# Attention denominator accumulators: first-step write as a multiply by ones on VectorE and GpSimd, without the nop there, and with a wait in place of the nop in the LayerNorm statistics

A Trainium2 kernel in raw Bass, reviewed for correctness before it was run.

## The reference

~~~python
import numpy as np
import jax
import jax.numpy as jnp
def _softmax(x, axis=-1):
    return jax.nn.softmax(x, axis=axis)
def _gelu(x):
    return jax.nn.gelu(x, approximate=True)
def _silu(x):
    return jax.nn.silu(x)
def _sigmoid(x):
    return jax.nn.sigmoid(x)
def _layernorm(x, axis=-1, eps=1e-05):
    m = jnp.mean(x, axis=axis, keepdims=True)
    v = jnp.var(x, axis=axis, keepdims=True)
    return (x - m) / jnp.sqrt(v + eps)
def _scatter_add(tgt, idx, src, axis=0):
    return tgt.at[idx].add(src)
def _segment_sum(src, seg, n):
    return jax.ops.segment_sum(src, seg, n)
kernel_name = 'mk_lm_tower_d1_tok_ids1024_r4_73f45f'
def setup_inputs(seed: int=0):
    np.random.seed(seed)
    _w = jnp.asarray
    def _rec_inputs():
        import jax
        import jax.numpy as jnp
        _rk = jax.random.key(seed)
        x = jax.random.randint(jax.random.fold_in(_rk, 1), (1, 2048), 0, 12500, jnp.int32)
        return x
    x = _rec_inputs()
    def _L0_tok_setup():
        import jax, jax.numpy as jnp
        import numpy as np
        VOCAB = 12500
        EMBED_DIM = 256
        HALF = EMBED_DIM // 2
        BATCH, SEQ = (32, 512)
        key = jax.random.key(seed)
        ks = jax.random.split(key, 7)
        token_ids = jax.random.randint(ks[0], (BATCH, SEQ), 0, VOCAB)
        token_table = jax.random.normal(ks[1], (VOCAB, HALF), dtype=jnp.float32)
        op_table = jax.random.normal(ks[2], (10, HALF), dtype=jnp.float32)
        var_table = jax.random.normal(ks[3], (10, HALF), dtype=jnp.float32)
        const_table = jax.random.normal(ks[4], (10, HALF), dtype=jnp.float32)
        struct_table = jax.random.normal(ks[5], (10, HALF), dtype=jnp.float32)
        special_table = jax.random.normal(ks[6], (VOCAB - 40, HALF), dtype=jnp.float32)
        return {'token_ids': token_ids, 'token_table': token_table, 'op_table': op_table, 'var_table': var_table, 'const_table': const_table, 'struct_table': struct_table, 'special_table': special_table}
    _L0_tok_all = _L0_tok_setup()
    _L0_tok_in = {k: v for k, v in _L0_tok_all.items() if k in ('token_table', 'op_table', 'var_table', 'const_table', 'struct_table', 'special_table')}
    del _L0_tok_all
    def _L0_attn_setup():
        import jax, jax.numpy as jnp
        import numpy as np
        import math
        N_HEAD = 16
        HEAD_DIM = 64
        N_EMBD = 256
        EPS_RMS = 1e-05
        U_L2_EPS = 1e-06
        def _get_alibi_slopes(n_heads):
            def pow2(n):
                start = 2 ** (-2 ** (-(math.log2(n) - 3)))
                return [start * start ** i for i in range(n)]
            if math.log2(n_heads).is_integer():
                return pow2(n_heads)
            c = 2 ** math.floor(math.log2(n_heads))
            s = pow2(c)
            extra = _get_alibi_slopes(2 * c)
            return s + extra[0::2][:n_heads - c]
        def _rmsnorm(x, w):
            var = jnp.mean(jnp.square(x), axis=-1, keepdims=True)
            return x * jax.lax.rsqrt(var + EPS_RMS) * w
        key = jax.random.key(seed)
        ks = jax.random.split(key, 9)
        B, T = (2, 512)
        H, D, C = (N_HEAD, HEAD_DIM, N_EMBD)
        x = jax.random.normal(ks[0], (B, T, C), dtype=jnp.float32)
        sc = 1.0 / math.sqrt(C)
        Wq = jax.random.normal(ks[1], (C, H * D), dtype=jnp.float32) * sc
        Wk = jax.random.normal(ks[2], (C, H * D), dtype=jnp.float32) * sc
        Wv = jax.random.normal(ks[3], (C, H * D), dtype=jnp.float32) * sc
        Wproj = jax.random.normal(ks[4], (H * D, C), dtype=jnp.float32) * (0.5 / math.sqrt(C) / math.sqrt(12))
        q_rms_w = jnp.ones((D,), dtype=jnp.float32)
        k_rms_w = jnp.ones((D,), dtype=jnp.float32)
        omega = jnp.full((H,), math.log(math.expm1(1.0)), dtype=jnp.float32)
        u = jax.random.normal(ks[5], (H, D), dtype=jnp.float32) * (1.0 / math.sqrt(D))
        return {'x': x, 'Wq': Wq, 'Wk': Wk, 'Wv': Wv, 'Wproj': Wproj, 'q_rms_w': q_rms_w, 'k_rms_w': k_rms_w, 'omega': omega, 'u': u}
    _L0_attn_all = _L0_attn_setup()
    _L0_attn_in = {k: v for k, v in _L0_attn_all.items() if k in ('Wq', 'Wk', 'Wv', 'Wproj', 'q_rms_w', 'k_rms_w', 'omega', 'u')}
    del _L0_attn_all
    def _L0_ffn_setup():
        import jax, jax.numpy as jnp
        import numpy as np
        B, S, DIM = (4, 1024, 256)
        BASE_COUPLING = 0.1
        NUM_CYCLES = 3
        def _gelu(x):
            return jax.nn.gelu(x, approximate=False)
        def _coupling_net(h, w1, b1, w2, b2, w3, b3, w4, b4):
            h = _gelu(h @ w1 + b1)
            h = _gelu(h @ w2 + b2)
            h = _gelu(h @ w3 + b3)
            return jax.nn.sigmoid(h @ w4 + b4)
        def _global_net(h, w1, b1, w2, b2, w3, b3):
            h = _gelu(h @ w1 + b1)
            h = _gelu(h @ w2 + b2)
            return jax.nn.sigmoid(h @ w3 + b3)
        def _twist(x):
            o_r, o_i, p_r, p_i = jnp.split(x, 4, axis=-1)
            return jnp.concatenate([p_r, -p_i, -o_r, o_i], axis=-1)
        key = jax.random.key(seed)
        ks = jax.random.split(key, 9)
        d = DIM
        def w(k, fan_in, fan_out):
            return jax.random.normal(k, (fan_in, fan_out), dtype=jnp.float32) / np.sqrt(fan_in).astype(np.float32)
        inp = {'x': jax.random.normal(ks[0], (B, S, d), dtype=jnp.float32)}
        cn_dims = [(d, d), (d, d // 2), (d // 2, d // 4), (d // 4, 1)]
        for i, (a, b) in enumerate(cn_dims):
            inp[f'cn_w{i + 1}'] = w(ks[1 + i], a, b)
            inp[f'cn_b{i + 1}'] = jnp.zeros((b,), dtype=jnp.float32)
        gc_dims = [(d, d // 2), (d // 2, d // 4), (d // 4, 1)]
        for i, (a, b) in enumerate(gc_dims):
            inp[f'gc_w{i + 1}'] = w(ks[5 + i], a, b)
            inp[f'gc_b{i + 1}'] = jnp.zeros((b,), dtype=jnp.float32)
        inp['adaptive_range'] = jnp.full((1,), 0.2, dtype=jnp.float32)
        return inp
    _L0_ffn_all = _L0_ffn_setup()
    _L0_ffn_in = {k: v for k, v in _L0_ffn_all.items() if k in ('cn_w1', 'cn_b1', 'cn_w2', 'cn_b2', 'cn_w3', 'cn_b3', 'cn_w4', 'cn_b4', 'gc_w1', 'gc_b1', 'gc_w2', 'gc_b2', 'gc_w3', 'gc_b3', 'adaptive_range')}
    del _L0_ffn_all
    return {'x': x, 'L0_tok_token_table': _L0_tok_in['token_table'], 'L0_tok_op_table': _L0_tok_in['op_table'], 'L0_tok_var_table': _L0_tok_in['var_table'], 'L0_tok_const_table': _L0_tok_in['const_table'], 'L0_tok_struct_table': _L0_tok_in['struct_table'], 'L0_tok_special_table': _L0_tok_in['special_table'], 'L0_attn_Wq': _L0_attn_in['Wq'], 'L0_attn_Wk': _L0_attn_in['Wk'], 'L0_attn_Wv': _L0_attn_in['Wv'], 'L0_attn_Wproj': _L0_attn_in['Wproj'], 'L0_attn_q_rms_w': _L0_attn_in['q_rms_w'], 'L0_attn_k_rms_w': _L0_attn_in['k_rms_w'], 'L0_attn_omega': _L0_attn_in['omega'], 'L0_attn_u': _L0_attn_in['u'], 'L0_ffn_cn_w1': _L0_ffn_in['cn_w1'], 'L0_ffn_cn_b1': _L0_ffn_in['cn_b1'], 'L0_ffn_cn_w2': _L0_ffn_in['cn_w2'], 'L0_ffn_cn_b2': _L0_ffn_in['cn_b2'], 'L0_ffn_cn_w3': _L0_ffn_in['cn_w3'], 'L0_ffn_cn_b3': _L0_ffn_in['cn_b3'], 'L0_ffn_cn_w4': _L0_ffn_in['cn_w4'], 'L0_ffn_cn_b4': _L0_ffn_in['cn_b4'], 'L0_ffn_gc_w1': _L0_ffn_in['gc_w1'], 'L0_ffn_gc_b1': _L0_ffn_in['gc_b1'], 'L0_ffn_gc_w2': _L0_ffn_in['gc_w2'], 'L0_ffn_gc_b2': _L0_ffn_in['gc_b2'], 'L0_ffn_gc_w3': _L0_ffn_in['gc_w3'], 'L0_ffn_gc_b3': _L0_ffn_in['gc_b3'], 'L0_ffn_adaptive_range': _L0_ffn_in['adaptive_range']}
def reference(x, L0_tok_token_table, L0_tok_op_table, L0_tok_var_table, L0_tok_const_table, L0_tok_struct_table, L0_tok_special_table, L0_attn_Wq, L0_attn_Wk, L0_attn_Wv, L0_attn_Wproj, L0_attn_q_rms_w, L0_attn_k_rms_w, L0_attn_omega, L0_attn_u, L0_ffn_cn_w1, L0_ffn_cn_b1, L0_ffn_cn_w2, L0_ffn_cn_b2, L0_ffn_cn_w3, L0_ffn_cn_b3, L0_ffn_cn_w4, L0_ffn_cn_b4, L0_ffn_gc_w1, L0_ffn_gc_b1, L0_ffn_gc_w2, L0_ffn_gc_b2, L0_ffn_gc_w3, L0_ffn_gc_b3, L0_ffn_adaptive_range):
    import jax
    import jax.numpy as jnp
    def _L0_tok_ref(token_ids, token_table, op_table, var_table, const_table, struct_table, special_table):
        import jax, jax.numpy as jnp
        import numpy as np
        VOCAB = 12500
        EMBED_DIM = 256
        HALF = EMBED_DIM // 2
        BATCH, SEQ = (32, 512)
        token_embeds = token_table[token_ids]
        cat_table = jnp.concatenate([op_table, var_table, const_table, struct_table, special_table], axis=0)
        category_embeds = cat_table[token_ids]
        return jnp.concatenate([token_embeds, category_embeds], axis=-1)
    def _L0_attn_ref(x, Wq, Wk, Wv, Wproj, q_rms_w, k_rms_w, omega, u):
        import jax, jax.numpy as jnp
        import numpy as np
        import math
        N_HEAD = 16
        HEAD_DIM = 64
        N_EMBD = 256
        EPS_RMS = 1e-05
        U_L2_EPS = 1e-06
        def _get_alibi_slopes(n_heads):
            def pow2(n):
                start = 2 ** (-2 ** (-(math.log2(n) - 3)))
                return [start * start ** i for i in range(n)]
            if math.log2(n_heads).is_integer():
                return pow2(n_heads)
            c = 2 ** math.floor(math.log2(n_heads))
            s = pow2(c)
            extra = _get_alibi_slopes(2 * c)
            return s + extra[0::2][:n_heads - c]
        def _rmsnorm(x, w):
            var = jnp.mean(jnp.square(x), axis=-1, keepdims=True)
            return x * jax.lax.rsqrt(var + EPS_RMS) * w
        B, T, C = x.shape
        H, D = (N_HEAD, HEAD_DIM)
        q = (x @ Wq).reshape(B, T, H, D)
        k = (x @ Wk).reshape(B, T, H, D)
        v = (x @ Wv).reshape(B, T, H, D)
        q = _rmsnorm(q, q_rms_w)
        k = _rmsnorm(k, k_rms_w)
        slopes = jnp.asarray(_get_alibi_slopes(H), dtype=jnp.float32)
        omega_eff = jax.nn.softplus(omega) * slopes
        u_n = u / jnp.maximum(jnp.linalg.norm(u, axis=-1, keepdims=True), U_L2_EPS)
        gate_logits = jnp.einsum('bthd,hd->bht', k, u_n) / math.sqrt(D)
        gate = jax.nn.softplus(gate_logits)
        idx = jnp.arange(T)
        dist = jnp.maximum(idx[:, None] - idx[None, :], 0).astype(jnp.float32)
        bias = -dist[None, None] * omega_eff[None, :, None, None] * gate[:, :, None, :]
        causal = idx[:, None] >= idx[None, :]
        bias = jnp.where(causal[None, None], bias, -jnp.inf)
        scale = 1.0 / math.sqrt(D)
        scores = jnp.einsum('bihd,bjhd->bhij', q, k) * scale + bias
        attn = jax.nn.softmax(scores, axis=-1)
        y = jnp.einsum('bhij,bjhd->bihd', attn, v).reshape(B, T, H * D)
        return y @ Wproj
    def _L0_ffn_ref(x, cn_w1, cn_b1, cn_w2, cn_b2, cn_w3, cn_b3, cn_w4, cn_b4, gc_w1, gc_b1, gc_w2, gc_b2, gc_w3, gc_b3, adaptive_range):
        import jax, jax.numpy as jnp
        import numpy as np
        B, S, DIM = (4, 1024, 256)
        BASE_COUPLING = 0.1
        NUM_CYCLES = 3
        def _gelu(x):
            return jax.nn.gelu(x, approximate=False)
        def _coupling_net(h, w1, b1, w2, b2, w3, b3, w4, b4):
            h = _gelu(h @ w1 + b1)
            h = _gelu(h @ w2 + b2)
            h = _gelu(h @ w3 + b3)
            return jax.nn.sigmoid(h @ w4 + b4)
        def _global_net(h, w1, b1, w2, b2, w3, b3):
            h = _gelu(h @ w1 + b1)
            h = _gelu(h @ w2 + b2)
            return jax.nn.sigmoid(h @ w3 + b3)
        def _twist(x):
            o_r, o_i, p_r, p_i = jnp.split(x, 4, axis=-1)
            return jnp.concatenate([p_r, -p_i, -o_r, o_i], axis=-1)
        global_context = x.mean(axis=1, keepdims=True)
        gf = _global_net(global_context, gc_w1, gc_b1, gc_w2, gc_b2, gc_w3, gc_b3)
        out = x
        for _ in range(NUM_CYCLES):
            tf = _coupling_net(out, cn_w1, cn_b1, cn_w2, cn_b2, cn_w3, cn_b3, cn_w4, cn_b4)
            combined = 0.7 * gf + 0.3 * tf
            coupling = BASE_COUPLING + adaptive_range * (combined - 0.5) * 2.0
            out = out + coupling * _twist(out)
        return out
    h = _L0_tok_ref(x, L0_tok_token_table, L0_tok_op_table, L0_tok_var_table, L0_tok_const_table, L0_tok_struct_table, L0_tok_special_table)
    h = h + _L0_attn_ref(_layernorm(h, axis=-1), L0_attn_Wq, L0_attn_Wk, L0_attn_Wv, L0_attn_Wproj, L0_attn_q_rms_w, L0_attn_k_rms_w, L0_attn_omega, L0_attn_u)
    h = h + _L0_ffn_ref(_layernorm(h, axis=-1), L0_ffn_cn_w1, L0_ffn_cn_b1, L0_ffn_cn_w2, L0_ffn_cn_b2, L0_ffn_cn_w3, L0_ffn_cn_b3, L0_ffn_cn_w4, L0_ffn_cn_b4, L0_ffn_gc_w1, L0_ffn_gc_b1, L0_ffn_gc_w2, L0_ffn_gc_b2, L0_ffn_gc_w3, L0_ffn_gc_b3, L0_ffn_adaptive_range)
    return h
_drawn_inputs = setup_inputs
def setup_inputs(seed=0):
    import zlib
    import numpy as np
    out = dict(_drawn_inputs(seed))
    spreads = {'L0_attn_q_rms_w': (1.0, 0.6),
     'L0_attn_k_rms_w': (1.0, 0.6),
     'L0_attn_omega': (0.5413248538970947, 0.6),
     'L0_ffn_cn_b1': (0.0, 2.0),
     'L0_ffn_cn_b2': (0.0, 2.0),
     'L0_ffn_cn_b3': (0.0, 2.0),
     'L0_ffn_gc_b1': (0.0, 2.0),
     'L0_ffn_gc_b2': (0.0, 0.8)}
    factors = {'L0_tok_op_table': 2.766,
     'L0_attn_u': 36.077,
     'L0_ffn_cn_w1': 7.234,
     'L0_ffn_cn_w2': 7.492,
     'L0_ffn_cn_w3': 5.992,
     'L0_ffn_cn_w4': 6.901,
     'L0_ffn_gc_w1': 64.0,
     'L0_ffn_gc_w2': 64.0,
     'L0_ffn_gc_w3': 5.609}
    for name, (base, spread) in spreads.items():
        noise = np.random.default_rng([zlib.crc32(name.encode()), seed]).standard_normal(out[name].shape)
        drawn = base * np.exp(spread * noise) if base else spread * noise
        out[name] = jnp.asarray(drawn.astype(out[name].dtype))
    for name, factor in factors.items():
        out[name] = (out[name] * factor).astype(out[name].dtype)
    return out
~~~

## The kernel before

This version passed the check below.

Parts that the change does not touch are left out, as marked.

~~~python
import concourse.bass as bass
from concourse import mybir
from contextlib import ExitStack
F32 = mybir.dt.float32
F32R = mybir.dt.float32r
F16 = mybir.dt.float16
BF16 = mybir.dt.bfloat16
I32 = mybir.dt.int32
U32 = mybir.dt.uint32
ALU = mybir.AluOpType
ACT = mybir.ActivationFunctionType
AX = mybir.AxisListType
T = 2048
HALF = 128
C = 256
H = 16
D = 64
P = 128
NT = T // P
NP = H // 2
BLK = 512
NB = T // BLK
TPB = BLK // P
SMALL = 10
NSMALL = 4 * SMALL
CYCLES = 3
FF_LOADS = 16
EPS = 1e-5
U_EPS = 1e-6
NEG = -1e30
FAR = 1e6
NC = 5
MAX_ROW = P - 1
S_RING, MX_RING, P_RING = 3, 2, 10
def at_least(eng, sem, value):
    if isinstance(value, int) and value <= 0:
        return
    eng.wait_ge(sem, value)
def block_tiles(b):
    return TPB * (b + 1)
BIAS_AT = [sum(block_tiles(x) for x in range(b)) for b in range(NB)]
STEPS = [(b, j) for b in range(NB) for j in range(block_tiles(b))]
NSTEP = len(STEPS)
MAXES = [(b, q, hd, ch) for b in range(NB) for q in range(TPB) for hd in range(2) for ch in range(b + 1)]
NMAX = len(MAXES)
MAX_END = [sum(m[0] <= b for m in MAXES) for b in range(NB)]
LEAD = NMAX - 2 * (NSTEP // 2)
def tower(nc, x, tok_table, op_table, var_table, const_table, struct_table, special_table,
# ... lines 49 to 53 left out
    with ctx:
        def sb(name, shape, dt, where=ctx):
            return where.enter_context(nc.sbuf_tensor(name, shape, dt))
        def sem(name):
            return ctx.enter_context(nc.semaphore(name))
        small_d = nc.dram_tensor("small_d", [NSMALL, HALF], F32).ap()
        qT_d = nc.dram_tensor("qT_d", [H, P, T], F16).ap()
        kT_d = nc.dram_tensor("kT_d", [H, P, T], F16).ap()
        v_d = nc.dram_tensor("v_d", [T, H * D], F32).ap()
        c_d = nc.dram_tensor("c_d", [NC * H, T], F16).ap()
        E = sb("E", [P, NT, C], F32)
# ... lines 65 to 73 left out
        BT = sb("BT", [P, H, NSTEP], F32)
        A1 = sb("A1", [P, 2, 2, T], F16)
        B1 = sb("B1", [P, 2, T], F16)
        BM = sb("BM", [P, 2, T], F16)
# ... lines 78 to 98 left out
        XN = sb("XN", [P, 2, C], F32, pre)
        XH = sb("XH", [P, 2, 2, P], F32R, pre)
        XL = sb("XL", [P, 2, 2, P], F32R, pre)
        SQ = sb("SQ", [P, 2 * H, D], F32, pre)
# ... lines 103 to 105 left out
        QN = sb("QN", [P, H, D], F32, pre)
        KN = sb("KN", [P, H, D], F32, pre)
        KW = sb("KW", [P, H, D], F32, pre)
        QT = sb("QT", [P, 2, H, P], F16, pre)
        KT = sb("KT", [P, 2, H, P], F16, pre)
        VS = sb("VS", [P, 2, H * D], F32, pre)
        STQ = sb("STQ", [P, H, 2 * P], F16, pre)
        STK = sb("STK", [P, H, 2 * P], F16, pre)
        GL = sb("GL", [P, NT + 1, H], F32, pre)
# ... lines 115 to 119 left out
        CP = sb("CP", [P, NT, H, NC], F16, pre)
        jc = sb("jc", [P, NT, H], F32, pre)
        at_j = sb("at_j", [P, NT], F32, pre)
        CT = sb("CT", [NC * H, T], F16, pre)
        pre.close()
        OT = sb("OT", [P, NP, T], F32)
# ... lines 126 to 128 left out
        V = sb("V", [P, NT, P], F32, att)
        PB = sb("PB", [P, P_RING, BLK], F32, att)
        acc = sb("acc", [P, 2, 2, BLK], F32, att)
        lnr = sb("lnr", [P, BLK], F32, att)
        R = sb("R", [P, BLK], F32, att)
        bts = sb("bts", [P, 2, 2, NSTEP], F32, att)
# ... lines 135 to 137 left out
        mrow = sb("mrow", [2 * 2 * TPB, P], F16, att)
        ones = sb("ones", [P, D], F32, att)
        att.close()
        TT = sb("TT", [P, 2, T], F32)
# ... lines 142 to 147 left out
        gmean = sb("gmean", [P, 2], F32)
        h1 = sb("h1", [P, 2, BLK], F32)
        h2 = sb("h2", [P, BLK], F32)
        h3 = sb("h3", [P, BLK], F32)
        th = sb("th", [P, BLK], F32)
        cp = sb("cp", [P, BLK], F32)
        du = sb("du", [P, BLK], F32)
        dw = sb("dw", [P, BLK], F32)
        gv = sb("gv", [P, 4], F32)
        w1 = sb("w1", [P, 2, C], F32)
# ... lines 158 to 169 left out
        PS = ctx.enter_context(nc.psum_tensor("PS", [P, 8, 512], F32))
        def bank(n):
            return PS[:, n, :]
        QB, KB, VB = PS[:, 0:2, :], PS[:, 2:4, :], PS[:, 4:6, :]
        TA, TB = 6, 7
        ld_ids, ld_small, ld_small2, ld_small3, ld_small4 = (sem(n) for n in ("ld_ids", "ld_small", "ld_small2", "ld_small3", "ld_small4"))
        ld_w = [sem(f"ld_w{i}") for i in range(6)]
        ld_u, ld_wp = sem("ld_u"), sem("ld_wp")
        idx_ready = sem("idx_ready")
        tok_in, spec_in = sem("tok_in"), sem("spec_in")
        small_in = [sem("small_in0"), sem("small_in1")]
# ... lines 181 to 201 left out
        s_done, exp_done, pv_done = sem("s_done"), sem("exp_done"), sem("pv_done")
        sums = [sem("sums_a"), sem("sums_b")]
        mx_done, mx_read = sem("mx_done"), sem("mx_read")
        nm_ready, mrow_in = sem("nm_ready"), sem("mrow_in")
        misc_done, misc_read = sem("misc_done"), sem("misc_read")
        r_ready, o_done = sem("r_ready"), sem("o_done")
        ffz, ld_ff, ff_set = sem("ffz"), sem("ld_ff"), sem("ff_set")
        proj_done, h_added, bn2_ready, ln2_sqrt = sem("proj_done"), sem("h_added"), sem("bn2_ready"), sem("ln2_sqrt")
# ... lines 210 to 216 left out
        class Chain:
            def __init__(self, s):
                self.s, self.base, self.n = s, 0, 0
            def inc(self, ins):
                ins.then_inc(self.s, 1)
                self.n += 1
            def wait(self, eng):
                eng.wait_ge(self.s, self.base + self.n)
        def tiles(eng, step, per_chain=None, chain=None):
            for t in range(2):
                step(t, t, 0)
            if chain is not None:
                base = chain.base + chain.n
                start = chain.n
                chain.n = 0
            with eng.Fori(1, NT // 2 - 1) as n:
                if chain is not None:
                    chain.base = (n - 1) * (2 * per_chain) + base
# ... lines 235 to 247 left out
        MISC = 7
        PER_BODY = 2 * NSTEP
        T_AT = {4: (2,), 20: (3,), 32: (0, 1)}
        BLOCK_END = [BIAS_AT[b] + block_tiles(b) for b in range(NB)]
        MISC_USES = []
        for k in range(PER_BODY):
            par, s_ = divmod(k, NSTEP)
            for b in range(NB):
                if (BLOCK_END[b] + 3) == s_:
                    MISC_USES.append((k, "sums", par, b))
            if s_ == 3 and par == 1:
                MISC_USES.append((k, "sums", 0, NB - 1))
            if s_ - 1 in T_AT:
                MISC_USES.append((k, "row", par, T_AT[s_ - 1]))
        MISC_USES.append((PER_BODY, "sums", 1, NB - 1))
        NMISC = len(MISC_USES)
        def misc_at(k):
            return [(i, *use[1:]) for i, use in enumerate(MISC_USES) if use[0] == k]
        def row_index(par, blocks):
            return next(i for i, use in enumerate(MISC_USES) if use[1:] == ("row", par, blocks))
        def sums_index(par, b):
            return next(i for i, use in enumerate(MISC_USES) if use[1:] == ("sums", par, b))
        def max_units(k):
            par, s_ = divmod(k, NSTEP)
            for j in range(2):
                m = LEAD + 2 * s_ + j
                yield NMAX * par + m, (par + m // NMAX) % 2, m % NMAX
        BLOCK_STARTS = [0] + MAX_END[:-1]
        def max_shape(m):
            b, qt, hd, c = MAXES[m]
            return b, qt, hd, c, (P * (qt + 1) if c == b else BLK)
        block = ctx.enter_context(nc.Block())
        def add_up(e, eng, iv, k, hd):
            par, s_ = divmod(k, NSTEP)
            b, j = STEPS[s_]
            c0 = P * max(j - TPB * b, 0)
            done = iv * PER_BODY + k
            src = PB[:, (2 * k + hd) % P_RING, c0:]
            dst = acc[:, b % 2, hd, c0:]
            e.wait_ge(exp_done, done * 2 + hd + 1)
            if j == 0:
                if (par, b) not in ((0, 0), (0, 1)):
                    two_ago = (par, b - 2) if b >= 2 else (par - 1, b + 2)
                    e.wait_ge(misc_done, iv * NMISC + sums_index(*two_ago) + 2)
                    e.nop()
                eng.tensor_copy(dst, src).then_inc(sums[hd], 1)
            else:
                e.wait_ge(sums[hd], done)
                eng.tensor_tensor(dst, dst, src, ALU.add).then_inc(sums[hd], 1)
        @block.sync
        def _(sp_):
            e = sp_
            e.dma_start(ids[:, :], x.rearrange("o (t p) -> p (o t)", p=P), allow_slow_non_contiguous=True).then_inc(ld_ids, 16)
            for i, (tab, s) in enumerate(((op_table, ld_small), (var_table, ld_small2), (const_table, ld_small3), (struct_table, ld_small4))):
                e.dma_start(small_d[SMALL * i:SMALL * (i + 1), :], tab).then_inc(s, 16)
            e.dma_start(ub[:, :, :].rearrange("p h d -> p (h d)"),
                        u.rearrange("h d -> (h d)").rearrange("(o n) -> o n", o=1).broadcast_to([P, H * D])).then_inc(ld_u, 16)
            for dst, src in ((qwb, q_w), (kwb, k_w), (GL[:, NT, :], omega)):
                n = src.shape[0]
                dst = dst[:, :] if dst is qwb or dst is kwb else dst
                e.dma_start(dst, src.rearrange("(o n) -> o n", o=1).broadcast_to([P, n])).then_inc(ld_u, 16)
            n = 0
            for m, w in enumerate((wq, wk, wv)):
                for half in range(2):
                    if n >= 2:
                        e.wait_ge(w_split, n - 1)
                    e.dma_start(wst[:, n % 2, :], w[P * half:P * (half + 1), :]).then_inc(ld_w[n], 16)
                    n += 1
            e.dma_start(wp[:, :, :], wproj.rearrange("(a p) n -> p a n", p=P)).then_inc(ld_wp, 16)
            def store(t, r, n):
                at_least(e, v_copied, t + 1)
                e.dma_start(v_d[bass.ds(t * P, P), :], VS[:, r, :]).then_inc(v_stored[r], 16)
                if r == 0 and not (isinstance(t, int) and t == 0):
                    stage(n - 1)
            def stage(n):
                e.wait_ge(stq_filled, n * 4 + 4)
                e.dma_start(qT_d[:, :, bass.ds(n * (2 * P), 2 * P)].rearrange("h r t -> r h t"), STQ[:, :, :]).then_inc(q_stored, 16)
                e.wait_ge(stk_filled, n * 4 + 4)
                e.dma_start(kT_d[:, :, bass.ds(n * (2 * P), 2 * P)].rearrange("h r t -> r h t"), STK[:, :, :]).then_inc(k_stored, 16)
            tiles(e, store)
            stage(NT // 2 - 1)
            e.wait_ge(ct_copied, 2)
            e.dma_start(c_d, CT[:, :]).then_inc(c_stored, 16)
            e.wait_ge(c_stored, 16)
            for r in range(2):
# ... lines 333 to 337 left out
            def chunk(c):
                return slice(BLK * c, BLK * (c + 1))
            def load_a1(q, r):
                e.dma_start(A1[0:D, r, :, :], kT_d[bass.ds(q * 2, 2), 0:D, :].rearrange("h r t -> r h t")).then_inc(ld_a1[r], 16)
                e.dma_start(A1[D:D + NC, r, :, :], c_d.rearrange("(h k) t -> k h t", k=NC)[:, bass.ds(q * 2, 2), :]).then_inc(ld_a1[r], 16)
            def high_queries(dst, q, c, s):
                e.dma_start(dst[0:D, :, chunk(c)], qT_d[bass.ds(q * 2, 2), D:P, chunk(c)].rearrange("h r t -> r h t")).then_inc(s, 16)
            def load_b(q, c):
                high_queries(B1, q, c, ld_b[c])
# ... lines 347 to 395 left out
            e.wait_ge(mrow_in, 64 + 128 * NP)
            e.wait_ge(o_done, 2 + NB * NP)
            e.nop().then_inc(att_over, 1)
            e.wait_ge(ffz, 5)
            loads = [(w1[:, :, :], cn_w1.rearrange("(a p) n -> p a n", p=P)), (w2[:, :, :], cn_w2.rearrange("(a p) n -> p a n", p=P)),
                     (w3[:, 0:D], cn_w3), (w4c[0:D, :], cn_w4), (gw1[:, :, :], gc_w1.rearrange("(a p) n -> p a n", p=P)),
                     (gw2[:, 0:D], gc_w2), (gw3c[0:D, :], gc_w3)]
            for i, (b_, n) in enumerate(((cn_b1[0:P], P), (cn_b1[P:C], P), (cn_b2, P), (cn_b3, D), (cn_b4, 0), (gc_b1, P), (gc_b2, D), (gc_b3, 0), (ada, 0))):
                src = b_.rearrange("(p o) -> p o", o=1) if n else b_.rearrange("(o n) -> o n", o=1).broadcast_to([P, 1])
                loads.append((bias[0:(n or P), i:i + 1], src))
            assert len(loads) == FF_LOADS
            for dst, src in loads:
                e.dma_start(dst, src).then_inc(ld_ff, 16)
            for b in range(NB):
                e.wait_ge(out_sum, 2 * (b + 1))
                e.dma_start(out[BLK * b:BLK * (b + 1), :].rearrange("(t p) c -> p t c", p=P), E[:, TPB * b:TPB * (b + 1), :]).then_inc(out_stored, 16)
            e.wait_ge(out_stored, 16 * NB)
        @block.gpsimd
        def _(e):
            g = nc.gpsimd
            ch = Chain(pl)
            e.wait_ge(ld_ids, 16)
            e.wait_ge(idx_ready, 1)
            for s in (ld_small, ld_small2, ld_small3, ld_small4):
                e.wait_ge(s, 16)
# ... lines 421 to 451 left out
                            base=0, pattern=[[1, P]], channel_multiplier=-1).then_inc(consts, 1)
            g.affine_select(out=mask_m[:, :], in_=mask_m[:, :], compare_op=ALU.is_ge, fill=NEG,
                            base=0, pattern=[[-1, P]], channel_multiplier=1).then_inc(consts, 1)
            for h in range(H):
                g.memset(slope[:, h:h + 1], 2.0 ** (-0.5 * (h + 1))).then_inc(consts, 1)
            for b in range(NB):
                n = block_tiles(b)
                g.iota(off_i[:, BIAS_AT[b]:BIAS_AT[b] + n], pattern=[[P, n]], base=-BLK * b, channel_multiplier=1).then_inc(consts, 1)
            for t in range(NT):
                if t + 4 < NT:
                    gather(t + 4)
                e.wait_ge(kn_ready, t + 1)
                g.tensor_tensor(KW[:, :, :], KN[:, :, :],
                                wqk[:, :].rearrange("p (o d) -> p o d", o=1).broadcast_to([P, H, D]), ALU.mult).then_inc(kw_ready, 1)
                if t + 4 < NT:
                    gather_small(t + 4)
                if t >= 10:
                    e.wait_ge(kw_ready, t + 1)
                if t == 10:
                    g.memset(A1[96:P, :, :, :], 8.0).then_inc(rows_set, 1)
                    e.wait_ge(rows_set, 1)
                if t == 11:
                    g.memset(A1[D:MAX_ROW, :, :, :], 0.0).then_inc(rows_set, 1)
                    e.wait_ge(rows_set, 2)
                if t == 12:
                    g.memset(B1[D:P, :, :], 0.0).then_inc(rows_set, 1)
                    e.wait_ge(rows_set, 3)
                if t == 13:
                    g.memset(BM[D:P, :, :], 0.0).then_inc(rows_set, 1)
                    e.wait_ge(rows_set, 4)
                if t == 14:
                    g.iota(B1[D:D + 3, :, :], pattern=[[0, 2 * NB], [1, BLK]], base=0, channel_multiplier=0,
                           allow_small_or_imprecise_dtypes=True).then_inc(rows_set, 1)
                    g.memset(BM[D:D + NC, :, :], 64.0).then_inc(rows_set, 1)
                    e.wait_ge(rows_set, 6)
                if t == 15:
                    g.iota(BM[D:D + 3, :, :], pattern=[[0, 2], [1, T]], base=0, channel_multiplier=0,
                           allow_small_or_imprecise_dtypes=True).then_inc(rows_set, 1)
                    e.wait_ge(rows_set, 7)
            with e.Fori(0, NP // 2) as iv:
                for k in range(PER_BODY):
                    add_up(e, g, iv, k, 1)
            e.wait_ge(att_over, 1)
            for z in (w3, w4, gw2, gw3, bias):
                g.memset(z[:, :], 0.0).then_inc(ffz, 1)
            g.memset(sgn[:, :], 1.0).then_inc(ffz, 1)
            e.wait_ge(ffz, 6)
            g.memset(sgn[D:P, :], -1.0).then_inc(ffz, 1)
            def update(n, b):
                e.wait_ge(dw_ready, n + 1)
                sl = slice(BLK * b, BLK * (b + 1))
                g.tensor_tensor(TT[:, 1, sl], TT[:, 1, sl], dw[:, :], ALU.subtract).then_inc(t1_new, 1)
            with e.Fori(0, CYCLES) as cyc:
                for b in range(NB):
                    update(cyc * NB + b, b)
        NCONST = 3 + 2 + H + NB
        @block.scalar
        def _(e):
            a = nc.scalar
            for n in range(6):
                e.wait_ge(ld_w[n], 16)
                a.activation(wh[:, n % 2, n // 2, :], wst[:, n % 2, :], ACT.Copy).then_inc(wh_ready, 1)
                if n == 1:
                    e.wait_ge(consts, 3)
                    for t in range(2):
                        e.wait_ge(bn_ready, t + 1)
                        a.activation(ls[:, t, :], mv[:, t, 1:2], ACT.Sqrt, bias=eps_t[:, 0:1]).then_inc(ln_sqrt, 1)
                    e.wait_ge(u_sq, 1)
                    a.activation(un[:, :], un[:, :], ACT.Sqrt).then_inc(u_norm, 1)
            e.wait_ge(xt_done, 1)
            a.activation(XH[:, 0, :, :].rearrange("p a n -> p (a n)"), bank(TB)[:, 0:C], ACT.Copy).then_inc(xh_ready, 1)
            def evac_q(t, r, n):
                for k, tb in enumerate((TA, TB)):
                    e.wait_ge(trq_done, t * 2 + k + 1)
                    if k == 0 and r == 0:
                        at_least(e, q_stored, n * 16)
                    a.activation(STQ[:, 8 * k:8 * k + 8, P * r:P * (r + 1)],
                                 bank(tb).bitcast(F16).rearrange("p (h n) -> p h n", n=P), ACT.Copy).then_inc(stq_filled, 1)
            def step(t, r, n):
# ... lines 531 to 568 left out
            with e.Fori(0, NP // 2) as iv:
                for k in range(PER_BODY):
# ... lines 571 to 577 left out
                    for hd in range(2):
                        unit = 2 * k + hd
                        e.wait_ge(s_done, iv * (2 * PER_BODY) + unit + 1)
                        if unit >= P_RING:
                            e.wait_ge(pv_done, iv * PER_BODY + (unit - P_RING) // 2 + 1)
                            e.wait_ge(sums[hd], iv * PER_BODY + (unit - P_RING) // 2 + 1)
                        a.activation(PB[:, unit % P_RING, c0:], s_bank(unit)[:, c0:], ACT.Exp,
                                     bias=bts[:, par, hd, s_:s_ + 1], scale=0.125).then_inc(exp_done, 1)
                    for i, kind, upar, what in misc_at(k) + (misc_at(PER_BODY) if k == PER_BODY - 1 else []):
# ... lines 587 to 590 left out
                        else:
                            e.wait_ge(misc_done, iv * NMISC + i + 2)
                            a.activation(lnr[:, :], bank(MISC), ACT.Ln).then_inc(misc_read, 1)
                            e.wait_ge(misc_read, iv * NMISC + i + 2)
                            e.wait_ge(o_done, iv * (2 * NB) + NB * upar + what + 2)
                            a.activation(R[:, :], lnr[:, :], ACT.Exp, scale=-1.0).then_inc(r_ready, 1)
            def transposed(t):
# ... lines 598 to 642 left out
        def _(e):
            pe = nc.tensor
            def xt(t_plus, r, tb, dvk):
# ... lines 646 to 649 left out
                last.then_inc(xt_done, 1)
            def project(dst, m, r, done, free, t):
                at_least(e, free, t)
                for ck in range(2):
                    k = 0
                    for half in range(2):
                        for xs, ws in ((XH, wh), (XH, wl), (XL, wh)):
                            last = pe.matmul(dst[:, ck, :], xs[:, r, half, :], ws[:, half, m, 512 * ck:512 * (ck + 1)],
                                             start=k == 0, stop=k == 5)
                            k += 1
# ... lines 660 to 708 left out
            def max_unit(m, r):
                b, qt, hd, c, n = max_shape(m)
                dst = mx_bank(m)[:, 0:n]
                q0 = BLK * b + P * qt
                last = pe.matmul(dst, BM[:, hd, q0:q0 + P], A1[:, r, hd, BLK * c:BLK * c + n], start=True, stop=c != b)
                if c == b:
                    last = pe.matmul(dst[:, P * qt:], identb[:, :], mask_m[:, :], start=False, stop=True)
                last.then_inc(mx_done, 1)
            def transpose_rows(n):
# ... lines 718 to 728 left out
            with e.Fori(0, NP // 2) as iv:
                def pv(k):
# ... lines 731 to 734 left out
                    if j == 0:
                        e.wait_ge(o_done, q * NB + b + 1)
                    if j >= TPB * b and j % TPB == 0:
                        e.wait_ge(ld_v[b], q * 16 + 16)
# ... lines 739 to 744 left out
                def misc(k):
                    for i, kind, upar, what in misc_at(k):
# ... lines 747 to 750 left out
                        else:
                            for hd in range(2):
                                e.wait_ge(sums[hd], iv * PER_BODY + NSTEP * upar + BLOCK_END[what])
                                last = pe.matmul(bank(MISC)[D * hd:D * (hd + 1), :], ones[:, :], acc[:, what % 2, hd, :], start=True, stop=True)
                            last.then_inc(misc_done, 1)
                for k in range(PER_BODY):
# ... lines 757 to 766 left out
                    for hd in range(2):
                        unit = 2 * k + hd
                        if unit >= S_RING:
                            e.wait_ge(exp_done, iv * (2 * PER_BODY) + unit - S_RING + 1)
                        dst = s_bank(unit)[:, c0:]
                        keys, queries = slice(P * j, P * (j + 1)), slice(BLK * b + c0, BLK * (b + 1))
                        pe.matmul(dst, A1[:, par, hd, keys], B1[:, hd, queries], start=True, stop=False)
                        if j >= TPB * b:
                            pe.matmul(dst[:, 0:P], identb[:, :], mask_s[:, :], start=False, stop=False)
                        pe.matmul(dst, A2[:, hd, keys], B2[:, hd, queries], start=False, stop=True).then_inc(s_done, 1)
                        at, mpar, m = units[hd]
                        if m == 0:
# ... lines 779 to 814 left out
            def layer1(n, b):
# ... lines 816 to 818 left out
                for out_half in range(2):
                    at_least(e, a_done[0], n * 2 - 1 + out_half)
                    for half in range(2):
                        last = pe.matmul(bank(out_half), w1[:, half, P * out_half:P * (out_half + 1)], TT[:, half, BLK * b:BLK * (b + 1)],
                                         start=half == 0, stop=half == 1)
                    last.then_inc(l_done[0], 1)
# ... lines 825 to 845 left out
                        for half in range(2):
                            last = pe.transpose(bank(6 + pr % 2)[:, C * i + P * half:C * i + P * (half + 1)], TT[:, half, P * t:P * (t + 1)], ident[:, :])
                    last.then_inc(out_t, 1)
            e.wait_ge(tt_copied, 2 * NT)
            for n in range(NB):
                for late, layer in ((3, layer4), (2, layer3), (1, layer2), (0, layer1)):
                    if n >= late:
                        layer(n - late, n - late)
            with e.Fori(1, CYCLES) as cyc:
                for b in range(NB):
                    for late, layer in ((3, layer4), (2, layer3), (1, layer2), (0, layer1)):
                        layer(cyc * NB + (b - late), (b - late) % NB)
            for n in range(CYCLES * NB, CYCLES * NB + 3):
                for late, layer in ((3, layer4), (2, layer3), (1, layer2)):
                    if n - late < CYCLES * NB:
                        layer(n - late, (n - late) % NB)
                stream_back(n - CYCLES * NB)
            stream_back(NB - 1)
        @block.vector
        def _(e):
            v = nc.vector
            ch = Chain(dv)
            e.wait_ge(ld_ids, 16)
            ch.inc(v.tensor_scalar(far[:, :], ids[:, :], float(NSMALL), FAR, ALU.is_lt, ALU.mult))
            ch.wait(e)
            v.scalar_tensor_tensor(spec_ids[:, :], ids[:, :], -float(NSMALL), far[:, :], ALU.add, ALU.add).then_inc(idx_ready, 1)
            e.wait_ge(ld_u, 64)
            ch.inc(v.tensor_tensor(tmp[:, :, :], ub[:, :, :], ub[:, :, :], ALU.mult))
            ch.wait(e)
            v.tensor_reduce(un[:, :], tmp[:, :, :], AX.X, ALU.add).then_inc(u_sq, 1)
            v.tensor_tensor(wqk[:, :], qwb[:, :], kwb[:, :], ALU.mult)
            ch.inc(v.tensor_tensor(ub[:, :, :], ub[:, :, :], kwb[:, :].rearrange("p (o d) -> p o d", o=1).broadcast_to([P, H, D]), ALU.mult))
            def stats(t, r, n):
                e.wait_ge(tok_in, t * 16 + 16)
                e.wait_ge(spec_in, t * 16 + 16)
                e.wait_ge(small_in[r], n * 16 + 16)
                tile = E[:, bass.ds(t, 1), :].rearrange("p o c -> p (o c)")
                ch.inc(v.bn_stats(bn6[:, r, :], tile))
                ch.wait(e)
                e.nop()
                v.bn_aggr(mv[:, r, :], bn6[:, r, :]).then_inc(bn_ready, 1)
            def norm(t, r):
                e.wait_ge(ln_sqrt, t + 1)
                ch.inc(v.reciprocal(lr[:, r, :], ls[:, r, :]))
                ch.wait(e)
                at_least(e, xt_done, t - 1)
                tile = E[:, bass.ds(t, 1), :].rearrange("p o c -> p (o c)")
                v.tensor_scalar(XN[:, r, :], tile, mv[:, r, 0:1], lr[:, r, 0:1], ALU.subtract, ALU.mult).then_inc(xn_ready, 1)
            def split_w(n):
                e.wait_ge(wh_ready, n + 1)
                v.tensor_tensor(wl[:, n % 2, n // 2, :], wst[:, n % 2, :], wh[:, n % 2, n // 2, :].bitcast(F32), ALU.subtract).then_inc(w_split, 1)
            split_w(0)
            split_w(1)
            stats(0, 0, 0)
            stats(1, 1, 0)
            norm(0, 0)
            norm(1, 1)
            e.wait_ge(u_norm, 1)
            ch.inc(v.tensor_scalar(un[:, :], un[:, :], U_EPS, float(D) ** 0.5, ALU.max, ALU.mult))
            ch.wait(e)
            ch.inc(v.reciprocal(un[:, :], un[:, :]))
            for half in range(2):
                e.wait_ge(ld_w[2 + half], 16)
                ch.wait(e)
                ch.inc(v.tensor_tensor(tmp[:, :, :], wst[:, half, :].rearrange("p (h d) -> p h d", d=D), ub[:, :, :], ALU.mult))
                ch.wait(e)
                ch.inc(v.tensor_reduce(wgf[:, half, :], tmp[:, :, :], AX.X, ALU.add))
                ch.wait(e)
                ch.inc(v.tensor_tensor(wgf[:, half, :], wgf[:, half, :], un[:, :], ALU.mult))
                split_w(2 + half)
            ch.wait(e)
            ch.inc(v.tensor_copy(wgh[:, :, :], wgf[:, :, :]))
            ch.wait(e)
            v.tensor_tensor(wgl[:, :, :], wgf[:, :, :], wgh[:, :, :].bitcast(F32), ALU.subtract).then_inc(w_split, 1)
            split_w(4)
            split_w(5)
            def xt_low(t_plus, r, tb):
                e.wait_ge(xh_ready, t_plus)
                v.tensor_tensor(XL[:, r, :, :].rearrange("p a n -> p (a n)"), bank(tb)[:, 0:C],
# ... lines 925 to 933 left out
            def step(t, r, n):
# ... lines 935 to 942 left out
                ch.wait(e)
                for dst, src, k, s in ((QN, QB, 0, qn_ready), (KN, KB, 1, kn_ready)):
                    v.tensor_tensor(dst[:, :, :], src.rearrange("p a (h d) -> p (a h) d", d=D),
                                    rr[:, H * k:H * (k + 1)].rearrange("p (h o) -> p h o", o=1).broadcast_to([P, H, D]), ALU.mult).then_inc(s, 1)
                if not last:
                    xt_low(t + 2, 1 - r, TA)
# ... lines 949 to 952 left out
                e.wait_ge(g_done, t + 1)
                v.tensor_tensor(GL[:, bass.ds(t, 1), :].rearrange("p o h -> p (o h)"), bank(TB)[:, 0:H], rr[:, H:2 * H], ALU.mult).then_inc(gl_ready, 1)
                if not first:
                    evac_k(t - 1, 1 - r, n - 1 if r == 0 else n)
# ... lines 957 to 960 left out
            e.wait_ge(gl_ready, NT)
            ch.inc(v.tensor_scalar(na[:, :, :], GL[:, :, :], -1.0, None, ALU.mult))
            ch.wait(e)
            v.tensor_tensor(na[:, :, :], na[:, :, :], GL[:, :, :], ALU.min).then_inc(sp_neg, 1)
# ... lines 965 to 969 left out
            e.wait_ge(consts, NCONST)
            ch.inc(v.tensor_tensor(cw[:, :], sp[:, NT, :], slope[:, :], ALU.mult))
            ch.inc(v.tensor_copy(off[:, :], off_i[:, :]))
            ch.wait(e)
            ch.inc(v.tensor_tensor(cc[:, :, :], sp[:, 0:NT, :], cw[:, :].rearrange("p (o h) -> p o h", o=1).broadcast_to([P, NT, H]), ALU.mult))
            ch.wait(e)
            ch.inc(v.tensor_scalar(rest[:, :, :], cc[:, :, :], -8.0, None, ALU.mult))
            ch.inc(v.tensor_scalar(at_j[:, :], off[:, BIAS_AT[NB - 1]:], float(BLK * (NB - 1)), 0.125, ALU.add, ALU.mult))
            ch.wait(e)
            ch.inc(v.tensor_tensor(jc[:, :, :], cc[:, :, :], at_j[:, :].rearrange("p (t o) -> p t o", o=1).broadcast_to([P, NT, H]), ALU.mult))
            for whole, k, end in ((rest, 0, False), (rest, 1, False), (rest, 2, True), (jc, 3, False), (jc, 4, True)):
                ch.wait(e)
# ... lines 982 to 987 left out
            for b in range(NB):
                n, o = block_tiles(b), BIAS_AT[b]
                v.tensor_tensor(BT[:, :, o:o + n], cc[:, 0:n, :].rearrange("p t h -> p h t"),
                                off[:, o:o + n].rearrange("p (o n) -> p o n", o=1).broadcast_to([P, H, n]), ALU.mult).then_inc(bt_ready, 1)
            e.wait_ge(k_stored, 16 * (NT // 2))
            e.wait_ge(v_stored[1], 16 * (NT // 2))
            e.wait_ge(c_stored, 16)
            v.memset(ones[:, :], 1.0).then_inc(o_done, 2)
            def max_read(m, r, count):
                b, qt, hd, c, n = max_shape(m)
                e.wait_ge(mx_done, count)
                v.tensor_reduce(mxp[:, r, b, 2 * qt + hd, c:c + 1], mx_bank(m)[:, 0:n], AX.X, ALU.max).then_inc(mx_read, 1)
            def negate(r, blocks, reads, links):
# ... lines 1001 to 1004 left out
                for i in range(len(blocks)):
                    ins = v.tensor_scalar(nm[:, i, :, :].rearrange("p h t -> p t h"), nmf[:, i, :, :], -0.125, None, ALU.mult)
                ins.then_inc(nm_ready, 1)
            for m in range(LEAD):
# ... lines 1009 to 1011 left out
            with e.Fori(0, NP // 2) as iv:
                def output(upar, b):
                    q = iv * 2 + upar
                    e.wait_ge(r_ready, q * NB + b + 1)
                    v.tensor_tensor(OT[:, bass.ds(q, 1), BLK * b:BLK * (b + 1)].rearrange("p o t -> p (o t)"), o_bank(b), R[:, :], ALU.mult).then_inc(o_done, 1)
                for k in range(PER_BODY):
                    par, s_ = divmod(k, NSTEP)
# ... lines 1019 to 1028 left out
                    for i, kind, upar, what in misc_at(k - 1):
                        if kind == "sums":
                            output(upar, what)
                add_up(e, v, iv, PER_BODY - 1, 0)
                output(1, NB - 1)
            fd = Chain(ff_dve)
            def norm2(t):
# ... lines 1036 to 1038 left out
                at_least(e, x2t_done, t - 1)
                v.tensor_scalar(X2[:, t % 2, :], E[:, t, :], mvb[:, t % 2, 0:1], lrb[:, t % 2, :], ALU.subtract, ALU.mult).then_inc(x2_ready, 1)
            for t in range(NT):
                e.wait_ge(proj_done, t + 1)
# ... lines 1043 to 1051 left out
            e.wait_ge(ffz, 7)
            for dst, src in ((w4, w4c), (gw3, gw3c)):
                v.tensor_copy(dst[0:D, :], src[0:D, :].broadcast_to([D, P])).then_inc(ff_set, 1)
            v.tensor_scalar(halfb[:, 0:1], bias[:, 4:5], 0.5, None, ALU.mult).then_inc(ff_set, 1)
            v.tensor_scalar(halfb[:, 1:2], bias[:, 7:8], 0.5, None, ALU.mult).then_inc(ff_set, 1)
            e.wait_ge(tt_copied, 2 * NT)
            fd.inc(v.tensor_reduce(gmean[:, :], gm[:, :, :], AX.X, ALU.add))
            fd.wait(e)
            v.tensor_scalar(gmean[:, :], gmean[:, :], 1.0 / T, None, ALU.mult).then_inc(gmean_ready, 1)
            fd.inc(v.tensor_scalar(cpl[:, 0:1], bias[:, 8:9], sgn[:, 0:1], 0.3, ALU.mult, ALU.mult))
            e.wait_ge(g_act, 3)
# ... lines 1063 to 1066 left out
            def update(n, b):
                sl = slice(BLK * b, BLK * (b + 1))
                e.wait_ge(a_done[3], n + 1)
                at_least(e, dw_ready, n)
                v.tensor_scalar(cp[:, :], th[:, :], cpl[:, 0:1], cpl[:, 1:2], ALU.mult, ALU.add).then_inc(cp_made, 1)
                e.wait_ge(cp_made, n + 1)
                v.tensor_tensor(du[:, :], cp[:, :], TT[:, 1, sl], ALU.mult).then_inc(du_ready, 1)
                at_least(e, t1_new, n)
                v.tensor_tensor(dw[:, :], cp[:, :], TT[:, 0, sl], ALU.mult).then_inc(dw_ready, 1)
                e.wait_ge(du_ready, n + 1)
                v.tensor_tensor(TT[:, 0, sl], TT[:, 0, sl], du[:, :], ALU.add).then_inc(t0_new, 1)
# ... lines 1078 to 1090 left out
_INS = ["x", "L0_tok_token_table", "L0_tok_op_table", "L0_tok_var_table", "L0_tok_const_table", "L0_tok_struct_table", "L0_tok_special_table",
# ... lines 1092 to 1094 left out
def kernel(**inputs):
# ... lines 1096 to 1101 left out
    for name in _INS:
        a = _np.ascontiguousarray(inputs[name])
        arrays[f"in_{name}_dram"] = a
        args.append(nc.dram_tensor(f"in_{name}_dram", a.shape, _mybir.dt.from_np(a.dtype), kind="ExternalInput").ap())
    args.append(nc.dram_tensor("out_0_dram", (T, C), F32, kind="ExternalOutput").ap())
# ... lines 1107 to 1110 left out
~~~

## The change

Each 512-query block of attention sums its exponentials into `acc`, head 0 on VectorE and head 1 on GpSimd. The first key tile of a block now starts the sum with `tensor_tensor(dst, src, ones..., ALU.mult)`, the same instruction kind as the later adds, directly behind its waits and without a nop. GpSimd waits once for the `ones` memset before its loop. In the LayerNorm statistics, a wait on the long-completed `idx_ready` replaces the nop between the `bn_stats` wait and `bn_aggr`.

~~~diff
--- before.py
+++ after.py
@@ -288,10 +288,9 @@
             if j == 0:
                 if (par, b) not in ((0, 0), (0, 1)):
                     two_ago = (par, b - 2) if b >= 2 else (par - 1, b + 2)
                     e.wait_ge(misc_done, iv * NMISC + sums_index(*two_ago) + 2)
-                    e.nop()
-                eng.tensor_copy(dst, src).then_inc(sums[hd], 1)
+                eng.tensor_tensor(dst, src, ones[:, 0:1].broadcast_to([P, BLK]), ALU.mult).then_inc(sums[hd], 1)
             else:
                 e.wait_ge(sums[hd], done)
                 eng.tensor_tensor(dst, dst, src, ALU.add).then_inc(sums[hd], 1)
         @block.sync
@@ -487,8 +486,9 @@
                 if t == 15:
                     g.iota(BM[D:D + 3, :, :], pattern=[[0, 2], [1, T]], base=0, channel_multiplier=0,
                            allow_small_or_imprecise_dtypes=True).then_inc(rows_set, 1)
                     e.wait_ge(rows_set, 7)
+            e.wait_ge(o_done, 2)
             with e.Fori(0, NP // 2) as iv:
                 for k in range(PER_BODY):
                     add_up(e, g, iv, k, 1)
             e.wait_ge(att_over, 1)
@@ -881,9 +881,9 @@
                 e.wait_ge(small_in[r], n * 16 + 16)
                 tile = E[:, bass.ds(t, 1), :].rearrange("p o c -> p (o c)")
                 ch.inc(v.bn_stats(bn6[:, r, :], tile))
                 ch.wait(e)
-                e.nop()
+                e.wait_ge(idx_ready, 1)
                 v.bn_aggr(mv[:, r, :], bn6[:, r, :]).then_inc(bn_ready, 1)
             def norm(t, r):
                 e.wait_ge(ln_sqrt, t + 1)
                 ch.inc(v.reciprocal(lr[:, r, :], ls[:, r, :]))
~~~

## The check

The check is the build for the chip, then a run in the instruction-level simulator with its race detector on. The run must end, and the outputs must be finite and agree with the reference within bounds. The ways it can end:

A. it passes
B. a data race: two accesses to the same memory (SBUF, PSUM or DRAM) that nothing orders, a PSUM bank conflict among them
C. a semaphore race: a wait that different increments can meet, or an increment or clear that is not ordered with a wait and can change what the wait sees
D. deadlock or hang: instructions wait on each other for ever, whether the build finds the cycle, the simulator stops, or the run times out
E. NaN or inf turns up in an output or on the way
F. wrong values: finite, but they differ from the reference by more than the check allows
G. a read of memory that was never written or still holds another tile's data, or an access out of bounds
H. the build refuses the kernel: no space, an operand or instruction that the hardware rules do not allow, or a check of the builder such as low-precision accumulation
I. the chip stops the program with an error

## The review, before the run

**`ones`, the new operand.** It is `[P, D]` F32 in the attention region. Its one writer is `v.memset(ones[:, :], 1.0).then_inc(o_done, 2)`, issued after the waits on `k_stored`, `v_stored` and `c_stored`. Until now only PE read it.

- GpSimd is ordered by the new `e.wait_ge(o_done, 2)` before its `Fori`. Only the memset can bring `o_done` to 2. The other increments come from `output`, which needs `r_ready`, which needs `sums[1]`, which GpSimd has not yet raised.
- VectorE has no direct wait on `o_done`, and same-engine read-after-write is not free. The order comes from elsewhere. LEAD = 80 - 40 = 40 max reads follow the memset, and the first `add_up` waits for `exp_done`. That exponential follows score work fed by the row maxima, which come through `mx_read` and `nm_ready`, both raised by VectorE instructions after the memset. The kernel already trusts a later VectorE increment to cover earlier VectorE writes: `wqk` has no increment, and GpSimd reads it behind `kn_ready`.
- Reuse after `att.close()`: the last read of `ones` by VectorE and GpSimd (par 1, b 3, j 0) precedes its `sums` increment. PE waits for `sums`, then come `misc_done`, `r_ready` and `o_done`. `att_over` waits for `o_done >= 2 + NB * NP`. This chain already protects `PB` and `acc`, which sit in the same region.

**Deadlock from the new GpSimd wait.** VectorE reaches the memset after `consts` and the stores. GpSimd has issued its `consts`, `kw_ready` and `rows_set` work before this wait, so there is no cycle.

**`acc` reuse.** The wait `iv * NMISC + sums_index(*two_ago) + 2` is unchanged and still stands directly before the write. A nop adds no completion, so removing it drops no edge. Cases (0,0) and (0,1) had no nop, and on later trips they still rely on `exp_done` behind ScalarE's `misc_done` wait. `sums` still gets one increment per step, so `e.wait_ge(sums[hd], done)` keeps its counts.

**Shapes and numerics.** At j = 0, `c0` is 0, so `dst`, `src` and the broadcast are all `[P, 512]`. All three are F32 and start at partition 0, so the different-quadrant rule of the Trainium skill's VectorE page does not apply. Multiplying by 1.0 is exact. GpSimd already runs `tensor_tensor` with a broadcast operand (`KW`), and `w4c` already uses `broadcast_to` on a trailing dimension of 1.

**Build limits on waits.** The j > 0 branch already puts two loop-valued waits before a `tensor_tensor` on both engines. The new j = 0 branch has the same form. `bn_stats` already follows three waits.

**`bn_aggr`.** The real dependency, `ch.wait(e)`, remains. `idx_ready` was raised once by VectorE near its start and is never cleared, so a wait for 1 always passes, and no other engine can be held by it.

**Port contention.** By the SBUF page of the Trainium skill, a VectorE instruction with two SBUF inputs contends with a GpSimd instruction that reads SBUF. That costs time, not correctness.

**Least trusted place.** The two removed nops deserve the least trust, because the code does not say why they were there. If a build rule required a separator, `bn_aggr` now sits directly behind a constant wait and the multiply behind a loop-valued one. The second form is proven by the neighbouring branch. The first is only likely. Next is VectorE's indirect ordering on `ones`.

Chances: A 80, B 6, C 2, D 2, E 1, F 1, G 1, H 6, I 1.

Forecast: A

## The result

The version passed the check.

## An earlier try

An earlier version of this change was refused by the build:

~~~text
AssertionError: tensor_tensor on nc.gpsimd: max with in0 dt.float32, in1 dt.float32 and out dt.float32 has no Pool-engine datapath: with a floating-point out the Pool engine runs only pow, or add, subtract and mult on floating-point inputs (neuron-cc: NCC_IBIR766 "the Pool engine only supports pow/add/subtract/mult for float TensorTensor", or NCC_IXCG966 / NCC_IXCG083 when in0 is a 32- or 64-bit integer); use nc.vector.tensor_tensor
  line 1106, in kernel: tower(nc, *args)
  line 412, in tower: @block.gpsimd
  line 492, in _: add_up(e, g, iv, k, 1)
  line 292, in add_up: eng.tensor_tensor(dst, src, src, ALU.max).then_inc(sums[hd], 1)
~~~

From that version to this one:

~~~diff
--- before.py
+++ after.py
@@ -283,19 +283,19 @@
             c0 = P * max(j - TPB * b, 0)
             done = iv * PER_BODY + k
             src = PB[:, (2 * k + hd) % P_RING, c0:]
             dst = acc[:, b % 2, hd, c0:]
             e.wait_ge(exp_done, done * 2 + hd + 1)
             if j == 0:
                 if (par, b) not in ((0, 0), (0, 1)):
                     two_ago = (par, b - 2) if b >= 2 else (par - 1, b + 2)
                     e.wait_ge(misc_done, iv * NMISC + sums_index(*two_ago) + 2)
-                eng.tensor_tensor(dst, src, src, ALU.max).then_inc(sums[hd], 1)
+                eng.tensor_tensor(dst, src, ones[:, 0:1].broadcast_to([P, BLK]), ALU.mult).then_inc(sums[hd], 1)
             else:
                 e.wait_ge(sums[hd], done)
                 eng.tensor_tensor(dst, dst, src, ALU.add).then_inc(sums[hd], 1)
         @block.sync
         def _(sp_):
             e = sp_
             e.dma_start(ids[:, :], x.rearrange("o (t p) -> p (o t)", p=P), allow_slow_non_contiguous=True).then_inc(ld_ids, 16)
             for i, (tab, s) in enumerate(((op_table, ld_small), (var_table, ld_small2), (const_table, ld_small3), (struct_table, ld_small4))):
                 e.dma_start(small_d[SMALL * i:SMALL * (i + 1), :], tab).then_inc(s, 16)
@@ -481,18 +481,19 @@
                 if t == 14:
                     g.iota(B1[D:D + 3, :, :], pattern=[[0, 2 * NB], [1, BLK]], base=0, channel_multiplier=0,
                            allow_small_or_imprecise_dtypes=True).then_inc(rows_set, 1)
                     g.memset(BM[D:D + NC, :, :], 64.0).then_inc(rows_set, 1)
                     e.wait_ge(rows_set, 6)
                 if t == 15:
                     g.iota(BM[D:D + 3, :, :], pattern=[[0, 2], [1, T]], base=0, channel_multiplier=0,
                            allow_small_or_imprecise_dtypes=True).then_inc(rows_set, 1)
                     e.wait_ge(rows_set, 7)
+            e.wait_ge(o_done, 2)
             with e.Fori(0, NP // 2) as iv:
                 for k in range(PER_BODY):
                     add_up(e, g, iv, k, 1)
             e.wait_ge(att_over, 1)
             for z in (w3, w4, gw2, gw3, bias):
                 g.memset(z[:, :], 0.0).then_inc(ffz, 1)
             g.memset(sgn[:, :], 1.0).then_inc(ffz, 1)
             e.wait_ge(ffz, 6)
             g.memset(sgn[D:P, :], -1.0).then_inc(ffz, 1)
~~~

## Which parts matter

Each of these was run through the same check:

- the change without its part at lines 292 to 293 (from `e.nop()`) of the kernel before: passed the check
- the change without its part at lines 491 to 491 (from `with e.Fori(0, NP // 2) as iv:`) of the kernel before: passed the check
- the change without its part at lines 885 to 885 (from `e.nop()`) of the kernel before: passed the check

## Why

**The instruction itself.** The earlier try wrote `eng.tensor_tensor(dst, src, src, ALU.max)` and the build refused it at the `nc.gpsimd` call; the VectorE block, written later, was not reached. Its message says that with a floating-point output the Pool engine runs only pow, or add, subtract and mult on floating-point inputs. `add_up` is one helper traced for both engines, with `e.wait_ge(o_done, 2)` now before the GpSimd loop, so an operation legal on VectorE alone is not enough. The version here uses `ALU.mult`, which is in that list and which GpSimd already ran for `KW`. One slip that breaks this place is therefore known from a build: an ALU operation outside the list.

**Shape and value.** With j = 0, `c0 = P * max(j - TPB * b, 0)` is 0 in every block. `dst`, `src` and `ones[:, 0:1].broadcast_to([P, BLK])` are then all 128 by 512 and F32. Multiplying by 1.0 leaves the exponential unchanged, so `acc` starts as it did with `tensor_copy`.

**Reading `ones` on GpSimd.** The writer is `v.memset(ones[:, :], 1.0).then_inc(o_done, 2)`. `o_done` starts at 0, and the next increments come from `output`, which needs `r_ready` and so both `sums`. The value 2 at GpSimd's wait therefore means the memset. The version without this wait also passed. That fits the first `e.wait_ge(exp_done, done * 2 + hd + 1)` already lying behind the memset, through row maxima that VectorE produces after it. Parts of that path are in omitted lines, so the run shows only that some other order satisfied the check.

**Reading `ones` on VectorE.** The printed lines show no wait on `o_done` before its first `add_up`. NMAX is 8 + 16 + 24 + 32 = 80 and LEAD is 80 - 40 = 40. So 40 max reads stand between the memset and the loop, and the `exp_done` wait follows. The race detector accepted this.

**Reuse of `acc`.** The wait `iv * NMISC + sums_index(*two_ago) + 2` is unchanged. The block ends are 4, 12, 24 and 40. For (1, 1) the pair two ago is (0, 3), whose sum is taken at step 3 of par 1, before the write at step 4. For (0, 0) and (0, 1) on a second trip, ScalarE's `e.wait_ge(misc_done, iv * NMISC + i + 2)` comes before the exponentials whose `exp_done` the write awaits. The multiply, like the copy it replaces, gives one `sums` increment for its step, so `e.wait_ge(sums[hd], done)` keeps its count.

**The nops.** In `stats` the dependency is `ch.wait(e)`, which stays. `idx_ready` was raised earlier by VectorE, so a wait for 1 passes at once. The full change has neither nop and passed. Putting the `bn_aggr` nop back passed, and putting back the pair of lines in `add_up` passed.

**Not settled.** Restoring lines 292 to 293 brings back the nop and `tensor_copy` together. Whether `tensor_copy` without the nop would pass was not run, nor was `bn_aggr` with neither the nop nor the `idx_ready` wait. Why the nops were there is not shown.

## On a chip

The VectorE page of the Trainium skill reports that a same-engine read with no semaphore can be stale on the chip, and that one intervening VectorE instruction removed it; here 40 max reads separate the memset of `ones` from the loop that holds its first VectorE use, by the code. The SBUF page of the Trainium skill says a VectorE instruction with two SBUF inputs contends with a GpSimd instruction that reads SBUF, so the time cost of the new form is open. Nothing shown is a chip run.

## The review in hindsight

The review was right. The deciding step was closing the Pool question by precedent: "GpSimd already runs `tensor_tensor` with a broadcast operand (`KW`)". That line uses `ALU.mult` with F32 `KN` and `KW`, and the refused `ALU.max` try shows that the operation was a real limit at this place. The review cited `KW` for the broadcast and did not name the operation as the thing to check, though the same line settles both.

It put GpSimd's order on the new `e.wait_ge(o_done, 2)`. That is valid, but the version without the wait passed as well. The chain the review traced for VectorE, from row maxima to `exp_done`, would have suggested that GpSimd's own `exp_done` wait may already be enough.

Its least trusted place, the removed nops, held in the run of the full change. The doubt was fair, since the code gives no reason for them.

## What to carry to other kernels

When one helper emits the same instruction on VectorE and GpSimd, check each ALU operation and dtype against the Pool engine: here the build refused float max there and accepted mult. When a constant tile gains new readers, find for each reading engine the wait that puts it behind the memset, and check whether an existing data wait already does. When a nop goes, confirm that the semaphore wait carrying the dependency stays, because a nop is no completion signal by the PSUM page of the Trainium skill.
